# A change to a kernel

A Trainium2 kernel in raw Bass. Each change is traced through the code before it is run; then its result is given, and at the end why.

## The inputs

From the reference program:

~~~python
kernel_name = 'mk_metaformer_d1_conv_nchw256_r4_a75ec5'
_drawn_inputs = setup_inputs
def setup_inputs(seed: int=0):
    np.random.seed(seed)
    _w = jnp.asarray
    def _rec_inputs():
        import jax
        import jax.numpy as jnp
        _gk = jax.random.key(seed)
        x = 7.22e-05 + 1 * jax.random.normal(jax.random.fold_in(_gk, 1), (8, 64, 16, 16), jnp.float32)
        return x
    x = _rec_inputs()
    def _L0_conv_setup():
        import jax, jax.numpy as jnp
        import numpy as np
        key = jax.random.key(seed)
        ks = jax.random.split(key, 7)
        B, C, H, W = (8, 64, 16, 16)
        Ck, Cv, Co = (32, 32, 64)
        s = lambda fan_in: 1.0 / np.sqrt(fan_in)
        return {'x': jax.random.normal(ks[0], (B, C, H, W), dtype=jnp.float32), 'w_kq': jax.random.normal(ks[1], (Ck, C), dtype=jnp.float32) * s(C), 'b_kq': jax.random.normal(ks[2], (Ck,), dtype=jnp.float32) * s(C), 'w_v': jax.random.normal(ks[3], (Cv, C), dtype=jnp.float32) * s(C), 'b_v': jax.random.normal(ks[4], (Cv,), dtype=jnp.float32) * s(C), 'w_o': jax.random.normal(ks[5], (Co, Cv), dtype=jnp.float32) * s(Cv), 'b_o': jax.random.normal(ks[6], (Co,), dtype=jnp.float32) * s(Cv)}
    _L0_conv_all = _L0_conv_setup()
    _L0_conv_in = {k: v for k, v in _L0_conv_all.items() if k in ('w_kq', 'b_kq', 'w_v', 'b_v', 'w_o', 'b_o')}
    del _L0_conv_all
    def _L0_ffn_setup():
        import jax, jax.numpy as jnp
        import numpy as np
        N_EXPERTS = 8
        TOP_K = 2
        key = jax.random.key(seed)
        ks = jax.random.split(key, 5)
        B, T, C, E, H = (8, 512, 64, 8, 682)
        scale = 1.0 / np.sqrt(C)
        return {'x': jax.random.normal(ks[0], (B, T, C), dtype=jnp.float32), 'router_w': jax.random.normal(ks[1], (E, C), dtype=jnp.float32) * scale, 'w1': jax.random.normal(ks[2], (E, H, C), dtype=jnp.float32) * scale, 'w2': jax.random.normal(ks[3], (E, C, H), dtype=jnp.float32) * (1.0 / np.sqrt(H)), 'w3': jax.random.normal(ks[4], (E, H, C), dtype=jnp.float32) * scale}
    _L0_ffn_all = _L0_ffn_setup()
    _L0_ffn_in = {k: v for k, v in _L0_ffn_all.items() if k in ('router_w', 'w1', 'w2', 'w3')}
    del _L0_ffn_all
    return {'x': x, 'L0_conv_w_kq': _L0_conv_in['w_kq'], 'L0_conv_b_kq': _L0_conv_in['b_kq'], 'L0_conv_w_v': _L0_conv_in['w_v'], 'L0_conv_b_v': _L0_conv_in['b_v'], 'L0_conv_w_o': _L0_conv_in['w_o'], 'L0_conv_b_o': _L0_conv_in['b_o'], 'L0_ffn_router_w': _L0_ffn_in['router_w'], 'L0_ffn_w1': _L0_ffn_in['w1'], 'L0_ffn_w2': _L0_ffn_in['w2'], 'L0_ffn_w3': _L0_ffn_in['w3']}
def setup_inputs(seed=0):
    import zlib
    import numpy as np
    out = dict(_drawn_inputs(seed))
    spreads = {}
    factors = {'L0_conv_b_kq': 4.796}
    for name, (base, spread) in spreads.items():
        noise = np.random.default_rng([zlib.crc32(name.encode()), seed]).standard_normal(out[name].shape)
        drawn = base * np.exp(spread * noise) if base else spread * noise
        out[name] = jnp.asarray(drawn.astype(out[name].dtype))
    for name, factor in factors.items():
        out[name] = (out[name] * factor).astype(out[name].dtype)
    return out
~~~

## The kernel

This version passes the check below. Parts that the changes do not touch are left out, as marked.

~~~python
from contextlib import ExitStack
import concourse.bass as bass
from concourse import mybir
F32 = mybir.dt.float32
BF16 = mybir.dt.bfloat16
I32 = mybir.dt.int32
U32 = mybir.dt.uint32
ALU = mybir.AluOpType
ACT = mybir.ActivationFunctionType
AX = mybir.AxisListType
B, C, N = 8, 64, 256
CK = 32
E, H = 8, 682
K_TOP = 2
# ... lines 15 to 17 left out
TPB = N // P
QUARTERS = 4
EPS = (1e-6, 1e-5)
PAIRS = B // 2
TPP = 2 * TPB
TX = E + C
UW = E + TX
UX = UW + 1
SUB = P
QUAD = 4
CAP = B * N
NS = E + (K_TOP * CAP - 1) // SUB
NQ = -(-NS // QUAD)
MOST = CAP // SUB
KNOWN = (2, 3, PAIRS)
PHASES = len(KNOWN)
OPENED = (0, 8, 16, NS)
assert all(OPENED[p + 1] <= -(-(K_TOP * 2 * N * KNOWN[p] - E * (SUB - 1)) // SUB) for p in range(PHASES - 1))
RW = C + 1
ID = C
FULL = H // P
# ... lines 39 to 42 left out
CHUNKS = FULL + 1
WW = HP + CHUNKS * C
STEPS = CHUNKS
PARK = K_TOP * CAP
# ... lines 47 to 52 left out
def metaformer(nc, x_tok, projections, value_output, experts, xs, ys, out):
    with ExitStack() as ctx:
# ... lines 55 to 58 left out
        psum = ctx.enter_context(nc.psum_tensor("psum", [P, 8, BLK], F32))
        bank = [psum[:, i, :] for i in range(8)]
# ... lines 61 to 63 left out
        before = sb("before", [P, P], BF16)
        ones = sb("ones", [P, P], BF16)
        carry = sb("carry", [P, PAIRS + 1, E], BF16)
# ... lines 67 to 79 left out
        wu_x = sb("wu_x", [P, 2 * UW])
# ... lines 81 to 83 left out
        xn = sb("xn", [P, PAIRS, TPB, 2, C])
        rows = sb("rows", [P, TILES, TX])
        xrows = sb("xrows", [P, TILES, K_TOP, RW])
# ... lines 87 to 102 left out
        chosen = sb("chosen", [P, TILES, K_TOP, E])
        taken = sb("taken", [P, TILES, E], BF16)
        in_pair = sb("in_pair", [P, E], BF16)
        place = sb("place", [P, 2, TPP, K_TOP, E])
        pos = sb("pos", [P, PAIRS, TPP * K_TOP], I32)
# ... lines 108 to 113 left out
        gates = sb("gates", [P, TILES, K_TOP])
# ... lines 115 to 138 left out
        hid = sb("hid", [P, 2, STEPS, BLK])
        y_cols = sb("y_cols", [P, 2, 2 * P])
        y_out = sb("y_out", [P, RING, QUAD, C])
        y_in = sb("y_in", [P, TILES, K_TOP, C])
        weighted = sb("weighted", [P, TILES, K_TOP, C])
# ... lines 144 to 149 left out
        x_based, biases_ready = sem("x_based"), sem("biases_ready")
        ident_zeroed, ident_made = sem("ident_zeroed"), sem("ident_made")
        center_made, rows_set = sem("center_made"), sem("rows_set")
# ... lines 153 to 161 left out
        kq_done, kq_ready = sem("kq_done"), sem("kq_ready")
        u_done, u_ready = sem("u_done"), sem("u_ready")
# ... lines 164 to 166 left out
        attn_done, sum_inverted, t_ready = sem("attn_done"), sem("sum_inverted"), sem("t_ready")
        moments_t_ready, tn_ready = sem("moments_t_ready"), sem("tn_ready")
        chosen_ready, taken_ready = sem("chosen_ready"), sem("taken_ready")
        rank_done, rank_read, pos_ready = sem("rank_done"), sem("rank_read"), sem("pos_ready")
        carry_ready, counts_ready = sem("carry_ready"), sem("counts_ready")
# ... lines 172 to 178 left out
        x_turned, x_cols_ready = sem("x_turned"), sem("x_cols_ready")
        h1_done, h3_done = sem("h1_done"), sem("h3_done")
        silu_done, hid_done, hid_used = sem("silu_done"), sem("hid_done"), sem("hid_used")
        y_copied, y_turned, y_out_ready = sem("y_copied"), sem("y_turned"), sem("y_out_ready")
        y_scattered = [sem(f"y_scattered{i}") for i in range(RING)]
        y_loaded = [sem(f"y_loaded{q}") for q in range(QUARTERS)]
        y_weighted, summed = sem("y_weighted"), sem("summed")
# ... lines 186 to 192 stand in the diff
        CONST_DMAS = 2
        def members(i):
            return range(min(QUAD, NS - QUAD * i))
        def landed_in(i):
            return 16 * sum(len(members(k)) for k in range(i % XRING, i + 1, XRING))
        def live(i, columns):
            return columns[:, 0:SUB * len(members(i))]
# ... lines 200 to 203 left out
        def pair(p):
            return slice(TPP * p, TPP * (p + 1))
        def phase_of(p):
            return next(k for k in range(PHASES) if p < KNOWN[k])
        def quads_of(p):
            return range(-(-OPENED[p] // QUAD), -(-OPENED[p + 1] // QUAD))
# ... lines 210 to 213 left out
        def all_scattered(engine):
            for r in range(RING):
                engine.wait_ge(y_scattered[r], 16 * sum(len(members(i)) for i in range(r, NQ, RING)))
        def load_results(engine, q):
            by_token = ys[0:PARK, :].rearrange("(p t k) c -> p t k c", t=TILES, k=K_TOP)
# ... lines 219 to 225 left out
        def _(sp):
            early = (slice(0, TPP), slice(TPP, TILES))
# ... lines 228 to 236 left out
            def load_weights(i, owners):
                if i >= WQUADS:
                    sp.wait_ge(hid_used, i - WQUADS + 1)
                for h in members(i):
                    slot = (QUAD * i + h) % WSLOTS
                    sp.dma_start(weights[:, slot, :], experts[bass.ds(owners[h], 1)].rearrange("o p c -> p (o c)")
                                 ).then_inc(w_loaded[slot], 16)
            def owners_of(i):
                return [sp.value_load(table[0:1, 0, QUAD * i + h:QUAD * i + h + 1], min_val=0, max_val=E - 1)
                        for h in members(i)]
            def rows_of(i):
                return [sp.value_load(table[0:1, 1, QUAD * i + h:QUAD * i + h + 1], min_val=0, max_val=E * CAP - SUB)
                        for h in members(i)]
            def load_rows(i, at):
                if i >= XRING:
                    sp.wait_ge(y_row_ready, i - XRING + 1)
                    sp.wait_ge(x_paired, i - XRING + 1)
                for h in members(i):
                    sp.dma_start(x_in[:, i % XRING, h, :], xs[bass.ds(at[h], SUB), :]).then_inc(x_in_loaded[i % XRING], 16)
            def landed(p):
# ... lines 257 to 268 stand in the diff
                    at = rows_of(i)
                    if i == quads_of(p)[0]:
                        landed(p)
                    load_rows(i, at)
                    load_weights(i, owners_of(i))
            all_scattered(sp)
            for q in range(0, QUARTERS, 2):
# ... lines 276 to 280 left out
        def _(pool):
# ... lines 282 to 284 left out
            def inverse_deviation(p):
                pool.wait_ge(moments_ready, p + 1)
                nc.gpsimd.tensor_scalar(variance[:, pair(p)], moments[:, pair(p), 1], EPS[0], None,
                                        ALU.add).then_inc(variance_ready, 1)
                pool.wait_ge(variance_ready, p + 1)
                nc.gpsimd.tensor_tensor(rstd[:, pair(p)], variance[:, pair(p)], neg_half[:, pair(p)],
                                        ALU.pow).then_inc(rstd_ready, 1)
            def add_biases(p):
                if p == 0:
                    pool.wait_ge(biases_ready, 1)
                    pool.wait_ge(x_loaded[1], 16)
                nc.gpsimd.tensor_tensor(x_base[:, pair(p), E:], x_sb[:, pair(p), :],
                                        bias_x[:, E:].unsqueeze(1).to_broadcast([P, TPP, C]), ALU.add).then_inc(x_based, 1)
            def t_deviation(p):
                pool.wait_ge(moments_t_ready, p + 1)
                nc.gpsimd.tensor_scalar(variance_t[:, pair(p)], moments_t[:, pair(p), 1], EPS[1], None,
                                        ALU.add).then_inc(variance_t_ready, 1)
                pool.wait_ge(variance_t_ready, p + 1)
# ... lines 303 to 311 stand in the diff
                    xs, bass.IndirectOffsetOnAxis(ap=pos[:, p, at:at + 1], axis=0),
                    xrows[:, TPP * p + at // K_TOP, at % K_TOP, :], None).then_inc(dispatched[phase_of(p)], 16)
            def scatter_result(j):
                i, h = divmod(j, QUAD)
                if h == 0:
                    pool.wait_ge(y_out_ready, i + 1)
# ... lines 318 to 326 left out
                                    pattern=[[-1, P]], channel_multiplier=1).then_inc(ident_made, 1)
            pool.wait_ge(ident_made, 2)
            inverse_deviation(0)
            nc.gpsimd.memset(ones[:], 1.0).then_inc(ones_made, 1)
            nc.gpsimd.memset(hid[:, :, FULL, :], 0.0).then_inc(hid_cleared, 1)
            nc.gpsimd.memset(upto[:], 1.0).then_inc(ones_made, 1)
# ... lines 333 to 352 stand in the diff
            add_biases(3)
            pool.wait_ge(tables_made, TABLES)
# ... lines 355 to 363 stand in the diff
        def _(act):
            def normalise(p):
                act.wait_ge(scale_ready, 2 * (p + 1))
                for m in range(2):
                    for i in range(TPB):
                        t = TPP * p + TPB * m + i
                        ins = nc.scalar.activation(xn[:, p, i, m, :], x_sb[:, t, :], ACT.Identity,
                                                   bias=shift_x[:, t:t + 1], scale=rstd[:, t:t + 1])
                ins.then_inc(xn_ready, 1)
            def xT_copy(p):
                act.wait_ge(xT_done, p + 1)
                if p >= 2:
                    act.wait_ge(u_done, p - 1)
                nc.scalar.copy(xT[:, p % 2, :], T_BANK).then_inc(xT_ready, 1)
            def kq_copy(p):
                act.wait_ge(kq_done, p + 1)
                if p >= 2:
                    act.wait_ge(sim_done, p - 1)
                nc.scalar.activation(kq[:, p % 2, :], K_BANK, ACT.Identity, bias=bk).then_inc(kq_ready, 1)
            def u_copy(p):
                act.wait_ge(u_done, p + 1)
                nc.scalar.copy(u_sb[:, pair(p), 0:UW].rearrange("p (m i) c -> p i m c", i=TPB),
                               U_BANK.rearrange("p (i m c) -> p i m c", i=TPB, c=UW)).then_inc(u_ready, 1)
            def exponentials(b):
                act.wait_ge(max_ready, b + 1)
                if b >= 2:
                    act.wait_ge(probsT_done, b - 1)
                for i in range(2):
                    ins = nc.scalar.activation(probs[:, b % 2, i, :], S_BANK[:, 2 * (b % 2) + i, :], ACT.Exp,
                                               bias=neg_max[:, b, i:i + 1])
                ins.then_inc(probs_ready, 1)
            def probsT_copy(b):
                act.wait_ge(probsT_done, b + 1)
                if b >= 2:
                    act.wait_ge(attn_done, b - 1)
                nc.scalar.copy(probsT[:, b % 2, :, :], PT_BANK[:].rearrange("p (j n) -> p j n", n=N)
                               ).then_inc(probsT_ready, 1)
            nc.scalar.preload_act_table(ACT.Exp)
# ... lines 402 to 432 stand in the diff
                    act.wait_ge(h3_done, STEPS * (i - 1))
                nc.scalar.copy(live(i, x_cols[:, i % 2, :]), live(i, X_BANK)).then_inc(x_cols_ready, 1)
            def silu(g):
                i, s = divmod(g, STEPS)
                act.wait_ge(h1_done, g + 1)
                if g >= 3:
                    act.wait_ge(hid_done, g - 2)
                if s < FULL:
                    nc.scalar.activation(live(i, act_sb[:, g % 3, :]), live(i, H1_BANK[g % 2]), ACT.Silu
                                         ).then_inc(silu_done, 1)
                else:
                    act.wait_ge(h3_done, g + 1)
                    nc.scalar.activation(act_sb[0:TAIL, g % 3, :].rearrange("p (k n) -> p k n", k=2),
                                         TAIL_BANKS[C:C + TAIL], ACT.Silu).then_inc(silu_done, 1)
# ... lines 447 to 451 left out
                whole, odd = P * (n // 2), C * (n % 2)
                ins = nc.scalar.copy(y_cols[:, i % 2, 0:whole], Y_BANK[:, 0:whole])
                if odd:
                    ins = nc.scalar.copy(y_cols[0:odd, i % 2, whole:whole + P], Y_BANK[0:odd, whole:whole + P])
                ins.then_inc(y_copied, 1)
            columns(0)
# ... lines 458 to 468 stand in the diff
            nc.scalar.activation(expo[:], shift[:], ACT.Exp).then_inc(exponents, 1)
            all_scattered(act)
            for q in range(1, QUARTERS, 2):
                load_results(act, q)
            for q in range(QUARTERS):
                if q >= 2:
                    store(act, q - 2, 1)
                act.wait_ge(result_turned, q + 1)
                nc.scalar.copy(result[:, images(q), :], bank[q][:, 0:N].rearrange("p (b n) -> p b n", n=P)
# ... lines 478 to 481 left out
        def _(dve):
# ... lines 483 to 487 left out
            def x_statistics(p):
                for t in range(TPP * p, TPP * (p + 1)):
                    ins = nc.vector.bn_stats(parts[:, 0, t, :], x_sb[:, t, :])
                chain(ins)
                for t in range(TPP * p, TPP * (p + 1)):
                    ins = nc.vector.bn_aggr(moments[:, t, :], parts[:, 0, t, :])
                ins.then_inc(moments_ready, 1)
            def scales(p):
                dve.wait_ge(rstd_ready, p + 1)
                nc.vector.scalar_tensor_tensor(out=shift_x[:, pair(p)], in0=moments[:, pair(p), 0], scalar=-1.0,
                                               in1=rstd[:, pair(p)], op0=ALU.mult, op1=ALU.mult).then_inc(scale_ready, 1)
                nc.vector.tensor_tensor(std[:, pair(p)], variance[:, pair(p)], rstd[:, pair(p)], ALU.mult
                                        ).then_inc(scale_ready, 1)
            def x_logits(p):
                dims = [P, TPP, E]
                dve.wait_ge(u_ready, p + 1)
                dve.wait_ge(scale_ready, 2 * (p + 1))
                chain(nc.vector.tensor_tensor(x_base[:, pair(p), 0:E], u_sb[:, pair(p), 0:E],
                                              std[:, pair(p)].unsqueeze(2).to_broadcast(dims), ALU.mult))
                nc.vector.tensor_tensor(x_base[:, pair(p), 0:E], x_base[:, pair(p), 0:E],
                                        bias_x[:, 0:E].unsqueeze(1).to_broadcast(dims), ALU.add).then_inc(logits_ready, 1)
            def row_max(b):
                dve.wait_ge(sim_done, b // 2 + 1)
                at = 2 * (b % 2)
                nc.vector.tensor_reduce(neg_max[:, b, :], S_BANK[:, at:at + 2, :], AX.X, ALU.max, negate=True
                                        ).then_inc(max_ready, 1)
            def residual(b):
                o = O_BANK[b % 2][:, 0:2 * (TX + 1)].rearrange("p (i c) -> p i c", c=TX + 1)
# ... lines 516 to 524 left out
                ins.then_inc(t_ready, 1)
            def tops(b):
                dve.wait_ge(t_ready, b + 1)
                for t in range(TPB * b, TPB * (b + 1)):
                    ins = nc.vector.max(out=sorted8[:, t, :], in_=rows[:, t, 0:E])
                chain(ins)
                for t in range(TPB * b, TPB * (b + 1)):
                    ins = nc.vector.max_index(out=index8[:, t, :], in_max=sorted8[:, t, :], in_values=rows[:, t, 0:E])
                chain(ins)
            def choose(p):
                if p == 0:
                    dve.wait_ge(tables_made, TABLES)
                dims = [P, TPP, K_TOP, E]
                nc.vector.tensor_tensor(chosen[:, pair(p), :, :],
                                        order[:].unsqueeze(1).unsqueeze(1).to_broadcast(dims),
                                        index8[:, pair(p), 0:K_TOP].unsqueeze(3).to_broadcast(dims),
                                        ALU.is_equal).then_inc(chosen_ready, 1)
                dve.wait_ge(chosen_ready, p + 1)
# ... lines 543 to 548 stand in the diff
                for t in range(TPP * p, TPP * (p + 1)):
                    ins = nc.vector.bn_aggr(moments_t[:, t, :], parts[:, 1, t, :])
                ins.then_inc(moments_t_ready, 1)
            def normalise_t(p):
                dve.wait_ge(rstd_t_ready, p + 1)
# ... lines 554 to 560 stand in the diff
                    dve.wait_ge(carry_ready, p)
                with nc.allow_low_precision(reason="counts: whole and below 2^8"):
                    chain(nc.vector.tensor_reduce(in_pair[:], taken[:, pair(p), :].rearrange("p t e -> p e t"), AX.X, ALU.add))
                nc.vector.tensor_tensor(carry[:, p + 1, :], carry[:, p, :], in_pair[:], ALU.add).then_inc(carry_ready, 1)
            def positions(p):
                dve.wait_ge(rank_done, p + 1)
                rank = RANK_BANK[:, 0:TPP * E].rearrange("p (t e) -> p t e", e=E)
                nc.vector.tensor_tensor(place[:, p % 2, :, :, :], chosen[:, pair(p), :, :],
                                        rank.unsqueeze(2).to_broadcast([P, TPP, K_TOP, E]), ALU.mult).then_inc(rank_read, 1)
                dve.wait_ge(rank_read, p + 1)
                with nc.allow_low_precision(reason="row numbers: whole and below 2^24"):
                    nc.vector.tensor_reduce(pos[:, p, :].rearrange("p (t c) -> p t c", c=K_TOP), place[:, p % 2, :, :, :],
                                            AX.X, ALU.add).then_inc(pos_ready, 1)
                for k in range(PHASES):
                    if KNOWN[k] == p + 1:
                        nc.vector.tensor_tensor(taken_by[:, k, :], RANK_BANK[:, TPP * E:(TPP + 1) * E], base[:],
                                                ALU.subtract).then_inc(counts_ready, 1)
            def subtiles_of_experts(p):
                dve.wait_ge(counts_ready, p + 1)
# ... lines 580 to 647 left out
            def weigh():
# ... lines 649 to 654 left out
                nc.vector.tensor_tensor(gates[:], expo[:, :, 0:K_TOP], share[:].unsqueeze(2).to_broadcast([P, TILES, K_TOP]),
                                        ALU.mult).then_inc(gates_ready, 1)
            nc.vector.memset(wu_x[:], 0.0).then_inc(rows_set, 1)
            nc.vector.memset(u_sb[:, :, UW:], 1.0).then_inc(rows_set, 1)
# ... lines 659 to 661 left out
            nc.vector.tensor_scalar(center[:], ident[0:C, 0:C].unsqueeze(1).to_broadcast([C, 2, C]), 1.0 / C, None,
                                    ALU.subtract).then_inc(center_made, 1)
            dve.wait_ge(x_loaded[0], 16)
            x_statistics(0)
            dve.wait_ge(products_done, 1)
            nc.vector.tensor_copy(wuT[:], bank[7][0:C, 0:2 * P]).then_inc(products_copied, 1)
            nc.vector.tensor_copy(wr[:], bank[6][0:C, 0:E]).then_inc(products_copied, 1)
# ... lines 669 to 674 stand in the diff
            for m in range(2):
# ... lines 676 to 688 stand in the diff
                if i >= 2:
                    dve.wait_ge(x_turned, i - 1)
                nc.vector.tensor_copy(x_pairs[:, i % 2, 0:n, :, :], x_in[:, slot, 0:n, 0:C].unsqueeze(2)
                                      .to_broadcast([P, n, 2, C])).then_inc(x_paired, 1)
                own = slice(QUAD * i, QUAD * i + n)
                ids = x_in[:, slot, 0:n, ID].bitcast(I32)
                if own.stop <= OPENED[PHASES - 1]:
                    nc.vector.tensor_copy(y_row[:, own], ids).then_inc(y_row_ready, 1)
                else:
# ... lines 698 to 728 stand in the diff
                dve.wait_ge(h3_done, g + 1)
                if i >= 2:
                    dve.wait_ge(hid_used, i - 1)
                if s < FULL:
                    nc.vector.tensor_tensor(live(i, hid[:, i % 2, s, :]), live(i, H3_BANK[g % 3]),
                                            live(i, act_sb[:, g % 3, :]), ALU.mult).then_inc(hid_done, 1)
                else:
                    nc.vector.tensor_tensor(hid[0:TAIL, i % 2, s, :].rearrange("p (k n) -> p k n", k=2), TAIL_BANKS[0:TAIL],
                                            act_sb[0:TAIL, g % 3, :].rearrange("p (k n) -> p k n", k=2),
                                            ALU.mult).then_inc(hid_done, 1)
            def results(i):
                dve.wait_ge(y_turned, i + 1)
                if i >= RING:
                    dve.wait_ge(y_scattered[i % RING], 16 * sum(len(members(k)) for k in range(i % RING, i, RING)))
                n = len(members(i))
# ... lines 744 to 754 stand in the diff
                    subtiles_of_experts(2)
                elif (i, s) == (1, 1):
                    owners_of_slots(2)
                elif (i, s) == (1, 3):
                    rows_of_slots(2)
                elif (i, s) == (1, 5):
                    occupancy(2)
                elif (i, s) == (3, 4):
                    gate_shifts()
            for i in range(NQ):
                for s in range(STEPS):
                    multiply(STEPS * i + s)
# ... lines 767 to 769 left out
                if i + 2 < NQ:
                    pair_up(i + 2)
            results(NQ - 1)
            weigh()
            dve.wait_ge(gates_ready, 1)
            for q in range(QUARTERS):
                dve.wait_ge(y_loaded[q], 16)
                nc.vector.tensor_tensor(weighted[:, quarter(q), :, :], y_in[:, quarter(q), :, :],
                                        gates[:, quarter(q), :].unsqueeze(3).to_broadcast([P, TILES // QUARTERS, K_TOP, C]),
                                        ALU.mult).then_inc(y_weighted, 1)
                dve.wait_ge(y_weighted, q + 1)
                nc.vector.tensor_tensor(total_y[:, quarter(q), :], weighted[:, quarter(q), 0, :],
                                        weighted[:, quarter(q), 1, :], ALU.add).then_inc(summed, 1)
        @block.tensor
        def _(pe):
            def transpose_x(p):
# ... lines 786 to 793 stand in the diff
            def key_query(p):
                pe.wait_ge(xT_ready, p + 1)
                nc.tensor.matmul(K_BANK, wk, xT[:, p % 2, :], start=True, stop=True).then_inc(kq_done, 1)
# ... lines 797 to 805 stand in the diff
                ins.then_inc(u_done, 1)
            def similarity(p):
                pe.wait_ge(kq_ready, p + 1)
                if p >= 1:
                    pe.wait_ge(probs_ready, 2 * p)
                for g in range(4):
                    part, i = slice(CK * g, CK * (g + 1)), g % 2
                    ins = nc.tensor.matmul(S_BANK[:, g, :], kq[part, p % 2, P * i:P * (i + 1)], kq[part, p % 2, :],
                                           start=True, stop=True)
                ins.then_inc(sim_done, 1)
            def transpose_probs(b):
                pe.wait_ge(probs_ready, b + 1)
                if b >= 1:
                    pe.wait_ge(probsT_ready, b)
                for i in range(2):
                    for j in range(2):
                        ins = nc.tensor.transpose(PT_BANK[:, N * j + P * i:N * j + P * (i + 1)],
                                                  probs[:, b % 2, i, P * j:P * (j + 1)], ident[:])
                ins.then_inc(probsT_done, 1)
            def attend(b):
                pe.wait_ge(probsT_ready, b + 1)
# ... lines 827 to 834 stand in the diff
                                               probsT[:, b % 2, j, P * i:P * (i + 1)], u_sb[:, 2 * b + j, E:],
                                               start=(j == 0), stop=(j == 1))
                ins.then_inc(attn_done, 1)
            def rank(p):
                if p == 0:
                    pe.wait_ge(tables_made, TABLES)
                else:
# ... lines 842 to 848 stand in the diff
                for t in range(TPP - 1):
                    nc.tensor.matmul(ranks[:, E * (t + 1):], ones[:], taken[:, first_ + t:first_ + t + 1, :]
                                     .to_broadcast([P, TPP - 1 - t, E]), start=False, stop=False)
                if p + 1 in KNOWN:
                    sums = RANK_BANK[:, TPP * E:(TPP + 1) * E]
                    for t in range(first_, first_ + TPP):
                        nc.tensor.matmul(sums, ones[:], taken[:, t, :], start=False, stop=False)
                    nc.tensor.matmul(sums, ones[:], carry[:, p, :], start=False, stop=False)
                nc.tensor.matmul(ranks, ones[:], carry[:, p:p + 1, :].to_broadcast([P, TPP, E]),
                                 start=False, stop=True).then_inc(rank_done, 1)
            pe.wait_ge(consts_loaded, 16 * CONST_DMAS)
            nc.tensor.matmul(bank[6][:, 2 * E:UW], wv[0:CK], wo[0:CK], start=True, stop=True)
            nc.tensor.matmul(bank[7][0:C, 0:P], wo[0:CK], wv[0:CK], start=True, stop=True)
            pe.wait_ge(row_set, 1)
            nc.tensor.matmul(bank[7][0:C, P:2 * P], wo, bv, start=True, stop=True)
            nc.tensor.matmul(bank[6][:, 2 * UW + E:2 * UW + TX], bv, wo, start=True, stop=True)
            pe.wait_ge(center_made, 1)
            nc.tensor.matmul(bank[6][:, 0:E], center[:], wr_in, start=True, stop=True).then_inc(products_done, 1)
            transpose_x(0)
            pe.wait_ge(products_copied, 2)
            nc.tensor.matmul(bank[6][:, E:2 * E], wuT[:, 0:P], wr[:], start=True, stop=True)
            nc.tensor.matmul(bank[6][:, 2 * UW:2 * UW + E], wuT[:, P:2 * P], wr[:], start=True, stop=True
                             ).then_inc(bias_logits_done, 1)
            key_query(0)
            similarity(0)
# ... lines 874 to 898 stand in the diff
                if i == 0:
                    pe.wait_ge(probsT_ready, B)
                else:
                    pe.wait_ge(x_cols_ready, i)
                for h in members(i):
                    ins = nc.tensor.transpose(X_BANK[:, P * h:P * (h + 1)], x_pairs[:, i % 2, h, :, :], ident[:])
                ins.then_inc(x_turned, 1)
            def up(g):
                i, s = divmod(g, STEPS)
# ... lines 908 to 935 left out
            def down(i):
                if i >= 1:
                    pe.wait_ge(y_copied, i)
                else:
                    pe.wait_ge(hid_cleared, 1)
                    pe.wait_ge(rank_read, PAIRS)
                    pe.wait_ge(counts_ready, PHASES)
                for s in range(STEPS):
                    pe.wait_ge(hid_done, STEPS * i + s + 1)
                    for h in members(i):
                        slot = (QUAD * i + h) % WSLOTS
                        at = SUB * h if s < FULL else tail_at(h)
                        ins = nc.tensor.matmul(Y_BANK[C * (h % 2):C * (h % 2 + 1), P * (h // 2):P * (h // 2 + 1)],
                                               weights[:, slot, HP + C * s:HP + C * (s + 1)], hid[:, i % 2, s, at:at + SUB],
                                               start=(s == 0 and h < 2), stop=(s == STEPS - 1), skip_group_check=True)
                ins.then_inc(hid_used, 1)
            def turn_y(i):
                pe.wait_ge(y_copied, i + 1)
                if i >= 1:
                    pe.wait_ge(y_out_ready, i)
                else:
                    pe.wait_ge(t_ready, B)
                n = len(members(i))
                for k in range(-(-n // 2)):
                    m = C * min(2, n - 2 * k)
                    ins = nc.tensor.transpose(R_BANK[:, P * k:P * k + m], y_cols[0:m, i % 2, P * k:P * (k + 1)], ident[0:m, 0:m])
                ins.then_inc(y_turned, 1)
            pe.wait_ge(probs_ready, B)
# ... lines 964 to 976 stand in the diff
            for b in range(B):
                at = P * (b % 2)
                for h in range(TPB):
                    nc.tensor.matmul(bank[b // 2][C * h:C * (h + 1), at:at + P], rows[:, TPB * b + h, E:TX], ident[:],
                                     start=(b % 2 == 0), stop=False)
            for q in range(QUARTERS):
                pe.wait_ge(summed, q + 1)
                for b in range(2 * q, 2 * (q + 1)):
                    at = P * (b % 2)
                    ins = nc.tensor.matmul(bank[q][:, at:at + P], total_y[:, tiles(b), :], ident[:],
# ... lines 987 to 1027 left out
~~~

## The check

Each version is built for the chip and then run in the instruction-level simulator with its race detector on. The run must end, and the outputs must be finite and agree with the reference within bounds. A version can fail by a data race, a semaphore race, a deadlock, NaN or inf, wrong values, a read of memory that it has not written, or a refusal by the build. The simulator fills memory that was never written with NaN and refuses most reads of bytes that still belong to an earlier tile.

## Change 1, to the kernel above

~~~diff
--- before.py
+++ after.py
@@ -186,7 +186,8 @@
         result_turned, result_ready = sem("result_turned"), sem("result_ready")
         stored = sem("stored")
         S_BANK, T_BANK, K_BANK, U_BANK = psum[:, 0:4, 0:N], bank[4][:, 0:N], bank[4][:, N:2 * N], bank[5][:, 0:4 * UW]
-        RANK_BANK, PT_BANK, O_BANK = bank[5][:, 4 * UW:4 * UW + (TPP + 1) * E], bank[6], (bank[7], bank[4])
+        RANK_BANK, PT_BANK = bank[5][:, 4 * UW:4 * UW + (TPP + 1) * E], bank[6]
+        O_BANK = (bank[7], bank[5][:, 4 * UW + (TPP + 1) * E:])
         H1_BANK, H3_BANK, Y_BANK, X_BANK, R_BANK = bank[0:2], (bank[3], bank[4], bank[2]), bank[5], bank[6], bank[7]
         TAIL_BANKS = psum[:, 1:3, 0:2 * SUB]
         TABLES = 9 + PHASES
@@ -257,12 +258,11 @@
                 sp.wait_ge(dispatched[p], 16 * TPP * K_TOP * (KNOWN[p] - (KNOWN[p - 1] if p else 0)))
             sp.wait_ge(table_ready, 1)
             load_weights(0, owners_of(0))
-            early_rows = [rows_of(0)]
+            early_rows, second_owners = [rows_of(0), rows_of(1)], owners_of(1)
             landed(0)
-            for i in quads_of(0):
-                load_rows(i, early_rows[i] if i < 1 else rows_of(i))
-                if i > 0:
-                    load_weights(i, owners_of(i))
+            load_rows(0, early_rows[0])
+            load_rows(1, early_rows[1])
+            load_weights(1, second_owners)
             for p in range(1, PHASES):
                 sp.wait_ge(table_ready, p + 1)
                 for i in quads_of(p):
@@ -303,9 +303,10 @@
                 nc.gpsimd.tensor_tensor(rstd_t[:, pair(p)], variance_t[:, pair(p)], neg_half[:, pair(p)],
                                         ALU.pow).then_inc(rstd_t_ready, 1)
             def scatter_row(p, at):
+                if at % K_TOP == 0:
+                    pool.wait_ge(tn_ready, TPP * p + at // K_TOP + 1)
                 if at == 0:
                     pool.wait_ge(pos_ready, p + 1)
-                    pool.wait_ge(tn_ready, p + 1)
                     if p == 0:
                         pool.wait_ge(xs_cleared, 16 * QUARTERS)
                 nc.gpsimd.indirect_dma_start(
@@ -333,20 +334,20 @@
             count_up(order[:], [[1, E]], 0, 0)
             count_up(carry[:, 0, :], [[CAP // P, E]], 0, 0)
             inverse_deviation(1)
+            inverse_deviation(2)
             pool.wait_ge(ones_made, 2)
             nc.gpsimd.affine_select(out=before[:], in_=ones[:], compare_op=ALU.is_gt, fill=0.0, base=0,
                                     pattern=[[1, P]], channel_multiplier=-1).then_inc(tables_made, 1)
             count_up(xrows[:].bitcast(I32)[:, :, :, ID], [[K_TOP, TILES], [1, K_TOP]], 0, TILES * K_TOP)
             count_up(base[:], [[CAP, E]], 0, 0)
             count_up(steps_sub[:], [[SUB, MOST]], SUB, 0)
-            add_biases(0)
-            inverse_deviation(2)
             for p in range(PHASES):
                 count_up(slot_at[:, OPENED[p]:OPENED[p + 1]], [[SUB, OPENED[p + 1] - OPENED[p]]], 0, 0)
             count_up(slot_no[:], [[1, 1]], 0, 1)
             count_up(y_row[:], [[SUB, NS]], PARK, 1)
             nc.gpsimd.affine_select(out=upto[:], in_=upto[:], compare_op=ALU.is_ge, fill=0.0, base=0,
                                     pattern=[[1, E], [-1, E]], channel_multiplier=0).then_inc(tables_made, 1)
+            add_biases(0)
             add_biases(1)
             inverse_deviation(3)
             add_biases(2)
@@ -355,9 +356,11 @@
             t_deviation(0)
             for p in range(PAIRS):
                 for at in range(TPP * K_TOP):
-                    if at == TPP * K_TOP - 2 and p + 1 < PAIRS:
+                    if p == 0 and at == TPP * K_TOP - 2 or p == 2 and at == TPP:
                         t_deviation(p + 1)
                     scatter_row(p, at)
+                if p == 1:
+                    t_deviation(2)
             for j in range(NS):
                 scatter_result(j)
         @block.scalar
@@ -402,31 +405,33 @@
             act.wait_ge(consts_loaded, 16 * CONST_DMAS)
             normalise(0)
             xT_copy(0)
+            kq_copy(0)
             normalise(1)
-            kq_copy(0)
+            exponentials(0)
             xT_copy(1)
+            exponentials(1)
             u_copy(0)
-            exponentials(0)
+            probsT_copy(0)
             kq_copy(1)
-            exponentials(1)
-            u_copy(1)
+            probsT_copy(1)
             normalise(2)
-            for p in range(PAIRS):
+            xT_copy(2)
+            kq_copy(2)
+            exponentials(2)
+            exponentials(3)
+            normalise(3)
+            for p in range(1, PAIRS):
                 probsT_copy(2 * p)
+                probsT_copy(2 * p + 1)
+                u_copy(p)
                 if p + 2 < PAIRS:
                     xT_copy(p + 2)
-                probsT_copy(2 * p + 1)
-                if p + 2 < PAIRS:
                     kq_copy(p + 2)
                 if p + 1 < PAIRS:
                     exponentials(2 * p + 2)
                     exponentials(2 * p + 3)
                 if p + 2 == PAIRS:
                     nc.scalar.preload_act_table(ACT.Silu)
-                if p + 2 < PAIRS:
-                    u_copy(p + 2)
-                if p + 3 < PAIRS:
-                    normalise(p + 3)
             def columns(i):
                 act.wait_ge(x_turned, i + 1)
                 if i >= 2:
@@ -458,11 +463,10 @@
             for i in range(NQ):
                 if i >= 1:
                     y_copy(i - 1)
-                silu(STEPS * i)
-                if i + 1 < NQ:
-                    columns(i + 1)
-                for s in range(1, STEPS):
+                for s in range(STEPS):
                     silu(STEPS * i + s)
+                    if s == (3 if i == 0 else 0) and i + 1 < NQ:
+                        columns(i + 1)
             y_copy(NQ - 1)
             nc.scalar.preload_act_table(ACT.Exp)
             act.wait_ge(shifted, 1)
@@ -543,6 +547,7 @@
                 nc.vector.tensor_tensor(taken[:, pair(p), :], chosen[:, pair(p), 0, :], chosen[:, pair(p), 1, :],
                                         ALU.add).then_inc(taken_ready, 1)
             def t_statistics(p):
+                dve.wait_ge(t_ready, 2 * (p + 1))
                 for t in range(TPP * p, TPP * (p + 1)):
                     ins = nc.vector.bn_stats(parts[:, 1, t, :], rows[:, t, E:TX])
                 chain(ins)
@@ -554,7 +559,7 @@
                 for t in range(TPP * p, TPP * (p + 1)):
                     ins = nc.vector.tensor_scalar(xrows[:, t, :, 0:C], rows[:, t:t + 1, E:TX].to_broadcast([P, K_TOP, C]),
                                                   moments_t[:, t, 0:1], rstd_t[:, t:t + 1], ALU.subtract, ALU.mult)
-                ins.then_inc(tn_ready, 1)
+                    ins.then_inc(tn_ready, 1)
             def carry_on(p):
                 dve.wait_ge(taken_ready, p + 1)
                 if p >= 1:
@@ -669,6 +674,7 @@
             scales(0)
             dve.wait_ge(x_loaded[1], 16)
             x_statistics(1)
+            x_statistics(2)
             dve.wait_ge(bias_logits_done, 1)
             dve.wait_ge(rows_set, 2)
             nc.vector.tensor_copy(bias_x[:], bank[6][:, 2 * UW:2 * UW + TX]).then_inc(biases_ready, 1)
@@ -676,13 +682,13 @@
                 part = slice(C * m, C * (m + 1))
                 nc.vector.tensor_copy(wu_x[part, UW * m:UW * (m + 1)], bank[6][part, 0:UW]).then_inc(wu_ready, 1)
             scales(1)
+            scales(2)
             row_max(0)
             row_max(1)
-            x_statistics(2)
+            x_statistics(3)
             dve.wait_ge(biases_ready, 1)
             x_logits(0)
-            scales(2)
-            x_statistics(3)
+            scales(3)
             def pair_up(i):
                 slot, n = i % XRING, len(members(i))
                 dve.wait_ge(x_in_loaded[slot], landed_in(i))
@@ -698,31 +704,31 @@
                     dve.wait_ge(keep_ready, 1)
                     nc.vector.copy_predicated(y_row[:, own], keep[:, own], ids).then_inc(y_row_ready, 1)
             for p in range(PAIRS):
-                if p >= 1:
-                    normalise_t(p - 1)
                 if p == KNOWN[0]:
                     subtiles_of_experts(0)
                     owners_of_slots(0)
                     rows_of_slots(0)
-                if p + 1 < PAIRS:
+                if p >= 1:
+                    x_logits(p)
+                if 1 <= p < PAIRS - 1:
                     row_max(2 * p + 2)
                     row_max(2 * p + 3)
-                for b in range(2 * p, 2 * p + 2):
-                    residual(b)
-                    tops(b)
+                residual(2 * p)
+                tops(2 * p)
+                residual(2 * p + 1)
+                t_statistics(p)
+                tops(2 * p + 1)
                 choose(p)
-                t_statistics(p)
                 carry_on(p)
-                if p + 1 < PAIRS:
-                    x_logits(p + 1)
                 if p == PAIRS - 1:
                     used_up(0)
                     subtiles_of_experts(1)
                 positions(p)
+                normalise_t(p)
                 if p == 0:
-                    scales(3)
+                    row_max(2)
+                    row_max(3)
             pair_up(0)
-            pair_up(1)
             def multiply(g):
                 i, s = divmod(g, STEPS)
                 dve.wait_ge(silu_done, g + 1)
@@ -744,11 +750,10 @@
                 nc.vector.tensor_copy(y_out[:, i % RING, 0:n, :], R_BANK[:, 0:C * n].rearrange("p (h c) -> p h c", c=C)
                                       ).then_inc(y_out_ready, 1)
             def tables_between(i, s):
-                if (i, s) == (0, 0):
-                    normalise_t(PAIRS - 1)
-                elif (i, s) == (0, 1):
+                if (i, s) == (0, 1):
                     owners_of_slots(1)
                 elif (i, s) == (0, 2):
+                    pair_up(1)
                     rows_of_slots(1)
                 elif (i, s) == (0, 5):
                     used_up(1)
@@ -786,8 +791,6 @@
                 pe.wait_ge(xn_ready, p + 1)
                 if p >= 1:
                     pe.wait_ge(kq_ready, p)
-                if p >= 3:
-                    pe.wait_ge(t_ready, 2 * (p - 2))
                 for i in range(TPB):
                     ins = nc.tensor.transpose(T_BANK[:, P * i:P * (i + 1)], xn[:, p, i, :, :], ident[:])
                 ins.then_inc(xT_done, 1)
@@ -797,9 +800,9 @@
             def value_out(p):
                 if p >= 1:
                     pe.wait_ge(u_ready, p)
-                if p >= 3:
-                    pe.wait_ge(counts_ready, sum(k <= p - 2 for k in KNOWN))
-                    pe.wait_ge(rank_read, p - 2)
+                    pe.wait_ge(t_ready, 2 * p)
+                    pe.wait_ge(rank_read, p)
+                    pe.wait_ge(counts_ready, sum(k <= p for k in KNOWN))
                 for i in range(TPB):
                     ins = nc.tensor.matmul(U_BANK[:, 2 * UW * i:2 * UW * (i + 1)], xT[:, p % 2, P * i:P * (i + 1)], wu_x[:],
                                            start=True, stop=True)
@@ -827,8 +830,6 @@
                 pe.wait_ge(u_ready, b // 2 + 1)
                 if b >= 2:
                     pe.wait_ge(t_ready, b - 1)
-                if b % 2:
-                    pe.wait_ge(kq_ready, min(b // 2 + 3, PAIRS))
                 for i in range(2):
                     for j in range(2):
                         ins = nc.tensor.matmul(O_BANK[b % 2][:, (TX + 1) * i:(TX + 1) * (i + 1)],
@@ -842,7 +843,8 @@
                     pe.wait_ge(carry_ready, p)
                     pe.wait_ge(rank_read, p)
                     pe.wait_ge(counts_ready, sum(k <= p for k in KNOWN))
-                pe.wait_ge(u_ready, min(p + 3, PAIRS))
+                pe.wait_ge(u_ready, p + 1)
+                pe.wait_ge(t_ready, 2 * (p + 1))
                 pe.wait_ge(taken_ready, p + 1)
                 first_, ranks = TPP * p, RANK_BANK[:, 0:TPP * E]
                 nc.tensor.matmul(ranks, before[:], taken[:, pair(p), :], start=True, stop=False)
@@ -874,25 +876,30 @@
             transpose_x(1)
             pe.wait_ge(wu_ready, 2)
             value_out(0)
+            pe.wait_ge(biases_ready, 1)
+            transpose_probs(0)
             key_query(1)
-            value_out(1)
-            for p in range(PAIRS):
-                if p == 0:
-                    pe.wait_ge(biases_ready, 1)
+            transpose_probs(1)
+            attend(0)
+            attend(1)
+            similarity(1)
+            transpose_x(2)
+            key_query(2)
+            rank(0)
+            for p in range(1, PAIRS):
                 transpose_probs(2 * p)
-                if p >= 1:
+                if p >= 2:
                     rank(p - 1)
+                transpose_probs(2 * p + 1)
+                value_out(p)
                 if p + 2 < PAIRS:
                     transpose_x(p + 2)
-                transpose_probs(2 * p + 1)
                 if p + 1 < PAIRS:
                     similarity(p + 1)
                 if p + 2 < PAIRS:
                     key_query(p + 2)
                 attend(2 * p)
                 attend(2 * p + 1)
-                if p + 2 < PAIRS:
-                    value_out(p + 2)
             rank(PAIRS - 1)
             def turn_x(i):
                 pe.wait_ge(x_paired, i + 1)
@@ -964,13 +971,12 @@
             pe.wait_ge(t_ready, B)
             turn_x(0)
             for i in range(NQ):
-                up(STEPS * i)
-                if i + 1 < NQ:
-                    turn_x(i + 1)
-                if i >= 1:
-                    turn_y(i - 1)
-                for s in range(1, STEPS):
+                for s in range(STEPS):
                     up(STEPS * i + s)
+                    if s == (2 if i == 0 else 0) and i + 1 < NQ:
+                        turn_x(i + 1)
+                    if s == 0 and i >= 1:
+                        turn_y(i - 1)
                 down(i)
             turn_y(NQ - 1)
             pe.wait_ge(hid_done, STEPS * NQ)
~~~

### Trace

1. The hunks, in order.
- `O_BANK[1]` moves from bank 4 to bank 5, columns 360 on.
- SP: `rows_of(1)` and `owners_of(1)` are read before `landed(0)`; quads 0 and 1 are written out.
- Pool: `scatter_row` waits on `tn_ready` per tile; `inverse_deviation(2)` is earlier, `add_biases(0)` later; `t_deviation(1..3)` are placed anew.
- ACT: the attention order is rewritten; `columns(1)` comes after `silu(3)`.
- DVE: `t_statistics` gains a `t_ready` wait; `tn_ready` rises once per tile; `x_statistics`, `scales`, `x_logits`, `row_max`, `normalise_t` move; `pair_up(1)` goes to `(0, 2)`.
- PE: `transpose_x` and `attend` lose bank 4 waits; `value_out` and `rank` get new bank 5 waits; the order is rewritten; `turn_x(1)` follows `up(2)`.

2. Sizes. P=128, TPP=4, UW=80, TX=72. U_BANK is columns 0:320 and RANK_BANK 320:360, so O_BANK[1] is 360:512, 152 columns. `residual` views 2*73=146 and `attend` writes 0:73 and 73:146. It fits in the 2 KiB bank.

3. Do start flags in the shared bank break a sum? The Trainium skill's PSUM page says a first matmul clears the written bits of the whole bank in its quadrants, not the data. `rank` opens with `start=True` and closes in one run of PE instructions; each `attend` pair j=0, 1 is adjacent; `value_out` never accumulates. MATMULs stay in program order, so no group is open when another starts. The `sums` matmuls find cleared bits, as intended.

4. Bank 5 collisions. PE order there is vo0, at1, rank0, vo1, at3, rank1, vo2, at5, rank2, vo3, at7, rank3. Readers are `u_copy` on ACT, odd `residual` and `positions` on DVE.
- at1: `u_ready` 1, so u_copy(0) has read.
- rank0: `u_ready` 1, `t_ready` 2, so residual(1) has signalled.
- vo1: `t_ready` 2, `rank_read` 1, `counts_ready` 0; positions(0) makes no `taken_by`.
- at3: `u_ready` 2; rank0's reader was awaited by vo1.
- rank1: `t_ready` 4, `rank_read` 1. vo2: `rank_read` 2, `counts_ready` 1, which covers the `taken_by` read in positions(1).
- at5: `u_ready` 3. rank2: `t_ready` 6. vo3: `rank_read` 3, `counts_ready` 2. at7: `u_ready` 4. rank3: `t_ready` 8.
ACT and DVE reads of bank 5 are separated by the same waits. `down(0)` waits for `rank_read` 4 and `counts_ready` 3, after rank3. The body of `residual` is partly unseen; its last instruction carries `t_ready`.

5. Removed bank 4 waits. In the attention part bank 4 now holds only T_BANK and K_BANK. `transpose_x(p)` waits `kq_ready` p, and ACT issues kq_copy(p-1) after xT_copy(p-1), so both reads are over. `key_query(p)` waits `xT_ready` p+1. In the attention part no DVE read and no `attend` write remains there, so the removed waits had nothing left to guard. H3 use comes after `probs_ready` B and `t_ready` B.

6. Other banks. Bank 6: `transpose_probs(0)` follows `wu_ready` 2, `products_copied` 2 and `biases_ready` 1, every reader of the products. Bank 7: attend(0) follows `products_copied`. attend(2) waits `t_ready` 1. Banks 0 to 3: similarity(1) waits `probs_ready` 2, and the exponentials follow the row maxima.

7. Can the new startup order deadlock? DVE: statistics 0, 1, 2, then scales(1), scales(2) need `rstd_ready` 3; Pool's inverse_deviation(2) needs only `moments_ready` 3, already produced. ACT: norm0, xT0, kq0, norm1, exp0. exp0 needs row_max(0), needs similarity(0), needs kq0. PE then does transpose_x(1), vo0, tp0; ACT goes xT1, exp1, u_copy(0), probsT 0, kq1. key_query(1) precedes tp1 and needs xT1 only. Then probsT 1, at0, at1, similarity(1).

8. First pair. ACT norm2 needs `scale_ready` 6, from scales(2). PE transpose_x(2), key_query(2) need xT2, which needs `u_done` 1. rank0 needs `taken_ready` 1 and the tables. The Pool tables precede `add_biases(0)`. DVE runs residual(0) to positions(0), then normalise_t(0) through Pool's t_deviation(0), whose predecessors need only `biases_ready` and `moments_ready` 4; x_statistics(3) comes before. Then row_max(2), (3) feed exp2, exp3. norm3 has `scale_ready` 8 from scales(3).

9. Middle trip, p=1. tp2, tp3 need `probs_ready` 4; probsT 3 needs `attn_done` 2, from at1. vo1 then u_copy(1) then x_logits(1). transpose_x(3) needs norm3 and `kq_ready` 3; xT3 needs `u_done` 2, vo1 before it. similarity(2) needs `kq_ready` 3 and `probs_ready` 4; row_max(4), (5) follow; key_query(3), kq3, exp4, exp5, at2, at3. kq3 needs `sim_done` 2. No ring.

10. p=2, p=3. tp4, rank1 (`taken_ready` 2), tp5, vo2, u_copy(2), x_logits(2); similarity(3) needs `kq_ready` 4 and `probs_ready` 6; at4, at5. Then exp6, exp7, tp6, rank2, tp7, vo3 with `t_ready` 6. probsT 7 needs `attn_done` 6, at5. x_logits(3) needs u_copy(3); at6, at7, rank3 follow.

11. Pool against DVE. t_deviation(1) stands before scatter (0,6) and needs `moments_t_ready` 2; DVE reaches it after normalise_t(0), needing no scatter. t_deviation(2) follows pair 1's scatters, which need `tn_ready` 8 from normalise_t(1). normalise_t(2) waits `rstd_t_ready` 3. t_deviation(3) at (2,4) needs t_statistics(3), after normalise_t(2), which gives `tn_ready` 12. Forward only.

12. Per-tile wait. Scatter (p, at) reads tile 4p+at//2 and waits 4p+at//2+1. The last is (3,7), tile 15, value 16; 16 increments exist. The increments stand on consecutive DVE instructions, and the engine is FIFO. Odd `at` reads the tile its even neighbour waited for.

13. Is `rows` read too early by `t_statistics`, now ahead of tops(2p+1)? The added `dve.wait_ge(t_ready, 2 * (p + 1))` closes it. `choose` follows tops(2p+1), ending in `chain`. moments_t reaches normalise_t through Pool's `rstd_t_ready`.

14. SP. Quads 0 and 1 are slots 0 to 7, and OPENED[1]=8, so `table_ready` 1 covers both early reads. Twelve loaded values are live across `landed(0)`, against four before; the Trainium skill does not give a register count. `landed(0)` still precedes both `load_rows`.

15. Expert loop. PE: up(0), up(1), up(2), turn_x(1), up(3). turn_x(1) needs `x_paired` 2, from DVE at (0,2), which, beside `x_in_loaded[1]` from SP's load_rows(1), needs at most multiply(2), silu(2) and up(2). ACT does silu(3), then columns(1); silu(3) needs up(3), past turn_x(1), and pair_up(1) does not need silu(3). pair_up(2) still comes later. The exact placing of the `tables_between` call is unseen; before or after multiply(2) both work. For i≥1 the order is as before.

16. Weighing. No race, cycle or altered value appears. The riskiest access is attend(2p+1) writing bank 5 beside `u_copy` and `positions`; `pe.wait_ge(u_ready, b // 2 + 1)`, with the waits of `value_out` and `rank`, closes it. Left over are the unseen body of `residual` and SP registers. The forecast is a pass.

Verdict before the run: it passes the check (chance of passing: 87 in 100).

### Result

The version passed the check. It also gave the right result on a Trainium2 chip.

## Why change 1 passed

A near version failed with a data race:

~~~text
RaceCondition: Single-core race (core 0)
READ(rows) without proper synchronization with prior op WRITE(rows) which is DVE instruction #62, but this READ is only synchronized with DVE instructions through #61.
Prior Instruction I-1981 : DVE TensorScalarPtr wait:S[sum_inverted]>=2 out=[dt.float32@rows_set+144:[[1152, 128], [1, 72]]] in=[dt.float32@psum_set+2920:[[4096, 128], [1, 72]], dt.float32@inv_sum_set+2:[[16, 128], [1, 1]], dt.float32@x_base_set+144:[[1152, 128], [1, 72]]] op0=AluOpType.mult reverse0=False op1=AluOpType.add reverse1=False apply_transpose=False is_tensor_scalar_addr=False is_scalar_tensor_tensor=True is_tensor_tensor_scan=False negate_second_output=False 
[cut]
~~~

From that version to this one:

~~~diff
--- before.py
+++ after.py
@@ -548,4 +548,5 @@
                                         ALU.add).then_inc(taken_ready, 1)
             def t_statistics(p):
+                dve.wait_ge(t_ready, 2 * (p + 1))
                 for t in range(TPP * p, TPP * (p + 1)):
                     ins = nc.vector.bn_stats(parts[:, 1, t, :], rows[:, t, E:TX])
~~~

The riskiest spot is `t_statistics(p)`, which now runs between `residual(2 * p + 1)` and `tops(2 * p + 1)`. Before the change, `tops(2p+1)` came first, and its `dve.wait_ge(t_ready, b + 1)` covered the `bn_stats` reads of `rows[:, t, E:TX]`. After the move, `tops(2p)` supplies only `t_ready` 2p+1. The added `dve.wait_ge(t_ready, 2 * (p + 1))` restores the missing count.

The near version differs by that one line. Its message names the writer: a DVE instruction with output `rows_set+144` and PSUM input +2920. 144 is 2·72, so tile 2. 2920 is 5·512+360, so the new `O_BANK[1]`. Both belong to `residual(1)`. The reader is cut off; it is likely `bn_stats` of tile 2 in `t_statistics(0)`.

The deciding rule comes from the message and the Trainium skill's VectorE page: program order and the DRAIN do not make a same-engine read-after-write safe; a semaphore does. The passing run and the chip run fit this. How the near version behaves on a chip was not run.

The trace in hindsight. The forecast was right. Step 13 decided it: it asked whether `rows` is read too early and closed on the exact line that the near version lacks. Step 1 is false where it says that `t_deviation(1..3)` are placed anew: `t_deviation(1)` stays before scatter (0,6), and only `t_deviation(2)` and `t_deviation(3)` move. Step 8 is false in two phrases. The first is "PE transpose_x(2), key_query(2) need xT2": only `key_query(2)` waits for `xT_ready` 3, while `transpose_x(2)` waits for `xn_ready` 3 and `kq_ready` 2, and `xT_copy(2)` itself waits for `transpose_x(2)`. The second is "whose predecessors need only `biases_ready` and `moments_ready` 4". Pool also passes `pool.wait_ge(x_loaded[1], 16)`, `pool.wait_ge(ones_made, 2)` and `pool.wait_ge(tables_made, TABLES)` before `t_deviation(0)`; none depends on the attention loop, so the no-deadlock finding stands. Step 16 ranked bank 5 as riskiest; the near version's fault lay in `rows`. Steps 4, 13, 14 and 15 lean partly on left-out lines: the `residual` body, `chain`, register supply and the `tables_between` call. The pass settles for this program the doubts on registers and placement.

To carry over. When a DVE read is moved ahead of a helper that held a semaphore wait, check that the read still has its own wait for the last DVE write of those bytes, since order on the engine does not supply it.
